# A change to a kernel

A Trainium2 kernel in raw Bass. Each change is traced through the code before it is run; then its result is given, and at the end why.

## The inputs

From the reference program:

~~~python
kernel_name = 'mk_gnn_ffn_d2_gnn_r8_45d8c4'
~~~

The reference program's inputs, by name, type and shape:

~~~text
x: float32 [6250, 256]
src: int32 [100000]
dst: int32 [100000]
edge_type_8: int32 [100000]
L0_gnn_W: float32 [8, 256, 256]
L0_gnn_attn_src: float32 [8, 32]
L0_gnn_attn_dst: float32 [8, 32]
L0_ffn_router_w: float32 [32, 256]
L0_ffn_router_b: float32 [32]
L0_ffn_W1: float32 [32, 256, 64]
L0_ffn_b1: float32 [32, 64]
L0_ffn_W2: float32 [32, 64, 256]
L0_ffn_b2: float32 [32, 256]
L1_gnn_weight: float32 [256, 256]
L1_gnn_attn_l: float32 [4, 64]
L1_gnn_attn_r: float32 [4, 64]
L1_ffn_Wr: float32 [256, 8]
L1_ffn_br: float32 [8]
L1_ffn_ln_g: float32 [8, 256]
L1_ffn_ln_b: float32 [8, 256]
L1_ffn_W1: float32 [8, 256, 1024]
L1_ffn_b1: float32 [8, 1024]
L1_ffn_W2: float32 [8, 1024, 256]
L1_ffn_b2: float32 [8, 256]
~~~

## The kernel

This version passes the check below. Parts that the changes do not touch are left out, as marked.

~~~python
import concourse.bass as bass
from concourse import mybir
from contextlib import ExitStack
F32 = mybir.dt.float32
I32 = mybir.dt.int32
F16 = mybir.dt.float16
BF16 = mybir.dt.bfloat16
ALU = mybir.AluOpType
ACT = mybir.ActivationFunctionType
AX = mybir.AxisListType
P = 128
N = 6250
D = 256
DC = D // P
NT = -(-N // P)
TAIL = N - (NT - 1) * P
NPAD = NT * P
E = 100000
R, H0, HD0 = 8, 8, 32
# ... lines 20 to 23 left out
W0 = D + H0
G = 2
GE = G * P
GROUPS0 = (E + NT * (GE - 1)) // GE + 1
SG = 4
STEPS0 = -(-GROUPS0 // SG)
ST = SG * G
# ... lines 31 to 43 left out
assert BITS ** SG <= 1 << 24 and NT <= BITS
assert STEPS % RING == 0 and WS0 == 4 and GROUPS0 <= STEPS0 * SG <= GT and GC * P >= GT
class Chain:
    def __init__(self, eng, sem):
        self.eng, self.sem, self.n = eng, sem, 0
# ... lines 49 to 52 left out
class Count:
    def __init__(self, stage, name, ahead):
        self.sem, self.ahead = stage.sem(name), ahead
    def start(self, eng):
        eng.sem_inc(self.sem, self.ahead)
    def done(self, eng, t):
        eng.wait_ge(self.sem, t + 1 + self.ahead)
    def slot(self, eng, t):
        eng.wait_ge(self.sem, t + 1)
class Landed:
    def __init__(self, stage, name, slots, dmas=1):
        self.sems, self.step = [stage.sem(f"{name}{u}") for u in range(slots)], 16 * dmas
    def start(self, eng):
        for sem in self.sems:
            eng.sem_inc(sem, self.step)
    def slot(self, eng, i, u):
        eng.wait_ge(self.sems[u], (i + 1) * self.step)
    def all(self, eng, n):
        for u, sem in enumerate(self.sems):
            eng.wait_ge(sem, ((n - u + len(self.sems) - 1) // len(self.sems) + 1) * self.step)
class Stage:
# ... lines 74 to 82 left out
    def sb(self, name, shape, dt=F32, side="left"):
        return self.ctx.enter_context(self.nc.sbuf_tensor(f"{self.name}_{name}", shape, dt, side=side))
    def banks(self, n=8):
        return [self.ctx.enter_context(self.nc.psum_tensor(f"{self.name}_bank{i}", [P, 512], F32)) for i in range(n)]
    def sem(self, name):
        self.sems.append(self.nc.alloc_semaphore(f"{self.name}_{name}"))
        return self.sems[-1]
# ... lines 90 to 97 left out
def flat(ap):
    names = " ".join("abcd"[: len(ap.shape) - 1])
    return ap.rearrange(f"p {names} -> p ({names})")
# ... lines 101 to 122 left out
class Norm:
    def __init__(self, nc, s, k, banks, known=None, work=None):
        self.nc, self.k, self.banks = nc, k, banks
# ... lines 126 to 132 stand in the diff
        self.t_ps = Count(s, "xnT_in_psum", 2)
        self.t_ok = Count(s, "xnT_ready", 2)
    def tile_stats(self, v, ch, t0, t1):
# ... lines 136 to 142 left out
    def statistics(self, v, ch):
# ... lines 144 to 150 left out
        self.xn_ok.start(v)
    def root(self, act):
        act.wait_ge(self.var_ok, 1)
        self.nc.scalar.activation(self.sd[:, :], self.var[:, :], ACT.Sqrt).then_inc(self.sd_ok, 1)
        self.t_ok.start(act)
    def normalise(self, v, t, u):
        self.t_ps.slot(v, t)
        self.nc.vector.tensor_scalar(self.xn[:, u, :], col(self.k.x, t), col(self.mean, t), col(self.rstd, t),
                                     ALU.subtract, ALU.mult).then_inc(self.xn_ok.sem, 1)
    def transpose(self, pe, t, u):
        self.xn_ok.done(pe, t)
        self.t_ok.slot(pe, t)
        for c in range(DC):
            last = self.nc.tensor.transpose(self.banks[u][:, c * P:(c + 1) * P], self.xn[:, u, c * P:(c + 1) * P], self.k.ident[:, :])
        last.then_inc(self.t_ps.sem, 1)
# ... lines 166 to 172 left out
    def lead(self, v, normalise, after):
        normalise(0, 0)
        normalise(1, 1)
        with v.Fori(0, (NT - 3) // 2) as i:
            for u in range(2):
                normalise(i * 2 + u + 2, u)
                after(i, u)
        normalise(NT - 1, 0)
# ... lines 181 to 190 stand in the diff
    ch.link(nc.vector.tensor_tensor(tmp, me, mo, ALU.subtract))
    ch.link(nc.vector.tensor_tensor(tmp, tmp, tmp, ALU.mult))
    ch.link(nc.vector.tensor_scalar(tmp, tmp, 0.25, EPS, ALU.mult, ALU.add))
# ... lines 194 to 203 left out
                                                    skip_runtime_bounds_check_because="the tables are built on the chip, within the bound")[1]
def relation_rows(nc, a, k):
    with Stage(nc, "rows") as s:
# ... lines 207 to 218 stand in the diff
        first, junk = s.sb("first_dst", [NT, NF], I32), s.sb("junk", [P, NF])
        lim, pos, pos_i = s.sb("limit", [NT, 2]), s.sb("position", [NT, 2]), s.sb("position_i", [NT, 2], I32)
        win = s.sb("window", [NT, 2, GE], I32)
        cut, need, need_i = s.sb("cut", [NT, 2]), s.sb("groups_of", [NT, 1]), s.sb("groups_of_i", [NT, 1], I32)
        bl, diag, lines = s.sb("block_line", [NT, 3]), s.sb("diagonal", [NT, 3, NT]), s.sb("block_lines", [P, 3, NT])
# ... lines 224 to 236 left out
        loaded = [s.sem(f"x_loaded{j}") for j in range(4)]
        weights = [s.sem(f"weights_loaded{j}") for j in range(2)]
# ... lines 239 to 245 stand in the diff
        node_ok, node_st, turn_ok, turn_ps, turn_free = (s.sem(n) for n in ("nodes_ready", "nodes_stored", "arrays_ready", "arrays_in_psum", "arrays_kept"))
        seen_in, mask_ok, mask_st = s.sem("node_rows_loaded"), s.sem("masks_ready"), s.sem("masks_stored")
        ends_in, gate_ok, gate_st = s.sem("ends_loaded"), s.sem("gates_ready"), s.sem("gates_stored")
# ... lines 249 to 256 stand in the diff
            eng.wait_ge(cleared, 1)
            with nc.allow_non_contiguous_dma(reason="attention vectors, one word a lane"):
                for h in range(H0):
                    p0 = h * HD0 % P
                    eng.dma_start(ablk[p0:p0 + HD0, h * HD0 // P, j * H0 + h:j * H0 + h + 1],
                                  a[name][h:h + 1, :].rearrange("a b -> b a")).then_inc(attn_in, 16)
        @block.gpsimd
        def _(pool):
# ... lines 265 to 285 left out
            for n in range(WIN0 // MC0):
# ... lines 287 to 297 left out
                parts = [(mask[:, :, 0, 1:GE], d[:, :, 1:GE], d[:, :, 0:GE - 1])] + [
                    (mask[:, :, 1 + j, 0:GE], d, d[:, :, e:e + 1].broadcast_to([P, MC0, GE])) for j, e in enumerate((0, GE - 1))]
                for j, (to, one_, other) in enumerate(parts):
                    nc.gpsimd.tensor_tensor(to, one_, other, ALU.subtract).then_inc(apart_ok, 1)
                for j, (to, one_, other) in enumerate(parts):
                    pool.wait_ge(apart_ok, 3 * n + j + 1)
                    nc.gpsimd.tensor_scalar(to, to, 0.0, None, ALU.is_equal).then_inc(mask_ok, 1)
# ... lines 305 to 308 left out
        def _(sp):
            line = lambda ap: ap.rearrange("(o e) -> o e", o=1)
# ... lines 311 to 317 stand in the diff
                load_x(1)
                sp.dma_start(k.first_s.rearrange("(t o) -> t o", o=1), a["dst"][0:NF * P].rearrange("(t p) -> t p", p=P)[:, 0:1]).then_inc(first_st, 16)
                sp.dma_start(e_row[:, :], a["src"].rearrange("(p e) -> p e", p=EP)).then_inc(edges, 16)
                sp.dma_start(e_type[:, :], a["edge_type_8"].rearrange("(p e) -> p e", p=EP)).then_inc(edges, 16)
                sp.dma_start(line(k.dst_s[0:E]), line(a["dst"])).then_inc(line_st, 16)
                sp.wait_ge(cleared, 4)
                sp.dma_start(line(k.row_s[E:]), ends_i[:, 0, :]).then_inc(line_st, 16)
                sp.dma_start(line(k.dst_s[E:]), ends_i[:, 1, :]).then_inc(line_st, 16)
                sp.wait_ge(first_st, 16)
                sp.dma_start(first[:, :], line(k.first_s).broadcast_to([NT, NF])).then_inc(first_in, 16)
                load_x(2)
                load_x(3)
                sp.wait_ge(cleared, 2)
# ... lines 331 to 397 stand in the diff
            v.wait_ge(iotas, 2)
            ch.link(nc.vector.tensor_copy(lane[:, :], iota_i[:, :]))
# ... lines 400 to 405 left out
            def stats(j):
                v.wait_ge(loaded[j], 16 if j < 3 else 32)
                for t in range(quarter[j], quarter[j + 1]):
                    last = nc.vector.bn_stats(k.stats[:, t, :], k.x[:, t, :])
                ch.link(last)
            def variance(j):
                part = slice(quarter[j], quarter[j + 1])
                moments(nc, ch, *(k.stats[:, part, i] for i in (1, 2, 4, 5)), norm.mean[:, part], norm.var[:, part], norm.tmp[:, part])
                v.sem_inc(norm.var_ok, 1)
            def scales(j):
                part = slice(quarter[j], quarter[j + 1])
                v.wait_ge(norm.sd_ok, j + 1)
                rsqrt_newton(nc, ch, norm.rstd[:, part], norm.tmp[:, part], norm.var[:, part], norm.sd[:, part])
            def edge_rows():
                v.wait_ge(edges, 32)
                ch.link(nc.vector.scalar_tensor_tensor(e_row[:, :], e_row[:, :], float(R), e_type[:, :], ALU.mult, ALU.add))
                v.sem_inc(rows_ok, 1)
            def positions():
# ... lines 424 to 431 left out
            def cuts():
# ... lines 433 to 436 left out
                ch.link(nc.vector.tensor_tensor(need[:, :], cut[:, 1:2], cut[:, 0:1], ALU.subtract))
# ... lines 438 to 442 left out
            def block_lines():
# ... lines 444 to 450 left out
            def groups():
# ... lines 452 to 461 left out
                ch.link(nc.vector.tensor_scalar(got[:, 1, :], got[:, 1, :], float(E), None, ALU.min))
                ch.link(nc.vector.tensor_tensor(got[:, 2, :], got[:, 2, :], got[:, 1, :], ALU.subtract))
# ... lines 464 to 467 left out
            def first_edges():
                v.wait_ge(first_nodes, 32)
                nc.vector.tensor_copy(ends_nf[:, :, :], ends_n[:, :, :]).then_inc(first_ok, 1)
            def keep_first():
                v.wait_ge(first_ps, 1)
# ... lines 473 to 486 stand in the diff
                    nc.vector.tensor_scalar(valid[:, c, :], lane[:, :], got[:, 2, c:c + 1], None, ALU.is_lt)
                ch.link(nc.vector.tensor_copy(turned[:, 0, :, :], g_row[:, :, :]))
            def turn1():
                ch.link(nc.vector.scalar_tensor_tensor(node[:, :, :], g_dst[:, :, :], 1.0, valid[:, :, :], ALU.add, ALU.mult))
                ch.link(nc.vector.tensor_scalar(node[:, :, :], node[:, :, :], -1.0, None, ALU.add))
                for c in range(GC):
                    nc.vector.tensor_scalar(turned[:, 1, c, :], g_dst[:, c, :], got[:, 3, c:c + 1], None, ALU.subtract)
            def turn2():
                ch.link(nc.vector.tensor_scalar(type_i[:, :, :], g_row[:, :, :], R - 1, None, ALU.bitwise_and))
                ch.link(nc.vector.tensor_tensor(turned[:, 1, :, :], turned[:, 1, :, :], valid[:, :, :], ALU.mult))
                ch.link(nc.vector.tensor_scalar(turned[:, 1, :, :], turned[:, 1, :, :], -1.0, None, ALU.add))
            def turn3():
# ... lines 499 to 502 left out
            def keep(n, j):
                to = (k.edge_row, k.minus_local, k.type_f)[n]
                v.wait_ge(turn_ps, n * G + j + 1)
                nc.vector.tensor_scalar(to[:, :].rearrange("p (g j) -> p g j", j=G)[:, :, j], bank[7][:, 0:GT], -1.0 if n == 1 else 1.0, None, ALU.mult).then_inc(turn_free, 1)
            def turn5():
# ... lines 508 to 521 left out
                ch.link(nc.vector.tensor_copy(gate[:, 3, :, 0:WK], h3(nxt[:, :])))
                ch.link(nc.vector.tensor_tensor(link[:, :], link[:, :], one[:, :], ALU.mult))
                ch.link(nc.vector.tensor_tensor(nxt[:, :], nxt[:, :], one[:, :], ALU.mult))
# ... lines 525 to 548 stand in the diff
                    pe.wait_ge(weights[r // 4], 16)
                if r >= 4:
                    pe.wait_ge(wt_free, r - 3)
                for fc in range(DC):
                    for oc in range(DC):
# ... lines 554 to 559 stand in the diff
                    o = (fc * R + r) * 2 * H0
                    for oc in range(DC):
                        last = nc.tensor.matmul(bank[6][:, o:o + 2 * H0], wn[:, r, oc, fc * P:(fc + 1) * P], ablk[:, oc, :],
                                                start=(oc == 0), stop=(oc == DC - 1))
# ... lines 564 to 597 stand in the diff
                        last = nc.tensor.transpose(bank[7][:, j * P:j * P + NT], ends_nf[:, j, :], k.ident[0:NT, 0:NT])
                    last.then_inc(first_ps, 1)
                if TURN0 <= t < TURN0 + 3 * G:
                    n, j = divmod(t - TURN0, G)
# ... lines 602 to 607 left out
def attend0(nc, a, k):
    with Stage(nc, "sum") as s:
        bank = s.banks()
        pick_b, side_b, w_b, sum_b = bank[0:2], bank[2], bank[3], bank[4:8]
        DVE, PE = mybir.EngineType.DVE, mybir.EngineType.PE
        ring = s.sb("ring", [P, RING * ST, W0])
# ... lines 614 to 617 left out
        rel, kept, part = s.sb("relation", [P, 2, ST, R]), s.sb("kept_relation", [P, ST, R * H0]), s.sb("dst_part", [P, ST, H0])
        score = s.sb("score", [P, 2, G, WK, H0])
        low, raw, seg, diff, ex = (s.sb(n, [P, GE]) for n in ("low", "raw", "segment_max", "under_max", "exp"))
        mask, gate = s.sb("masks", [P, 2, 3, MW]), s.sb("gates", [1, 2, 4, H0, K18])
        ends = s.sb("ends", [1, 2, H0, K18])
        S = H0 * K18 + 2
# ... lines 624 to 635 left out
        off_ok, far_ok, turned, picked, rel_ok, kept_ok, part_ok, scored = (s.sem(n) for n in (
            "lane_distance_ready", "distance_ready", "one_hot_T_ready", "dst_half_in_psum", "relation_ready", "relation_kept", "part_ready", "scored"))
# ... lines 638 to 676 left out
        def _(act):
            act.wait_ge(minus_ok, 1)
            def turn(n):
# ... lines 680 to 685 left out
                nc.scalar.activation(flat(hotT[:, p, :, :]), far[:, p, :], ACT.Relu, scale=-1.0, bias=k.ones[:, 0:1]).then_inc(turned, 1)
            def one_hot(m):
# ... lines 688 to 695 left out
                nc.scalar.activation(flat(hot[:, m % 3, :, :]), off[:, :], ACT.Relu, scale=-1.0, bias=k.ones[:, 0:1]).then_inc(hot_ok, 1)
            def window(w):
# ... lines 698 to 702 left out
                nc.scalar.activation(ring[:, w % 2 * WS0 * ST:(w % 2 + 1) * WS0 * ST, D:W0], w_b[:, 0:GE].rearrange("p (t h) -> p t h", h=H0), ACT.Copy).then_inc(w_ok, 1)
# ... lines 704 to 713 left out
        def _(v):
# ... lines 715 to 720 left out
            lane8 = k.iota[:, 0:R].rearrange("p (o r) -> p o r", o=1).broadcast_to([P, ST, R])
            spread = lambda t, n, w: t[:, n * ST:(n + 1) * ST].rearrange("p (t o) -> p t o", o=1).broadcast_to([P, ST, w])
            def relation(n):
                nc.vector.tensor_tensor(rel[:, n % 2, :, :], spread(k.type_f, n, R), lane8, ALU.is_equal).then_inc(rel_ok, 1)
            def keep(n):
                v.wait_ge(picked, n + 1)
                v.wait_ge(rel_ok, n + 1)
                nc.vector.tensor_tensor(kept[:, :, :].rearrange("p t (r h) -> p t r h", r=R), pick_b[n % 2][:, :].rearrange("p (t r h) -> p t r h", t=ST, r=R),
                                        rel[:, n % 2, :, :].rearrange("p t (r o) -> p t r o", o=1).broadcast_to([P, ST, R, H0]), ALU.mult).then_inc(kept_ok, 1)
            def reduce(n):
                v.wait_ge(kept_ok, n + 1)
                nc.vector.reduce_sum(part[:, :, :], kept[:, :, :].rearrange("p t (r h) -> p t h r", r=R), AX.X).then_inc(part_ok, 1)
            def add_src(n):
# ... lines 734 to 736 left out
                nc.vector.tensor_tensor(score[:, n // WS0 % 2, :, o:o + SG, :], part[:, :, :].rearrange("p (g j) h -> p j g h", j=G),
                                        ring[:, z:z + ST, D:W0].rearrange("p (g j) h -> p j g h", j=G), ALU.add).then_inc(scored, 1)
            def messages(m, half):
                v.wait_ge(w_ok, m // WS0 + 1)
                t0 = m % RING * ST + half * ST // 2
                to = ring[:, t0:t0 + ST // 2, 0:D].rearrange("p t (h d) -> p t h d", h=H0)
                o = (m % WS0 * ST + half * ST // 2) * H0
                by = w_b[:, o:o + ST // 2 * H0].rearrange("p (t h o) -> p t h o", t=ST // 2, o=1).broadcast_to([P, ST // 2, H0, HD0])
                nc.vector.tensor_tensor(to, to, by, ALU.mult).then_inc(msg_ok, 1)
            def add(g, b):
# ... lines 747 to 749 left out
                nc.vector.tensor_tensor(col(k.acc, b), sum_b[g % SG][:, 0:W0], col(k.acc, b), ALU.add).then_inc(added, 1)
            def leaky(w):
                v.wait_ge(score_ps, w + 1)
                nc.vector.tensor_scalar(low[:, :], side_b[:, 0:GE], 0.2, None, ALU.mult).then_inc(low_ok, 1)
                v.wait_ge(low_ok, w + 1)
                nc.vector.tensor_tensor(raw[:, :], side_b[:, 0:GE], low[:, :], ALU.max).then_inc(raw_ok, 1)
# ... lines 756 to 776 left out
            def new_top(w):
# ... lines 778 to 780 left out
                nc.vector.tensor_tensor(drop[:, :], carry[:, 0, 0, :], top[:, :], ALU.subtract).then_inc(drop_ok, 1)
# ... lines 782 to 784 left out
            def under_max(w):
# ... lines 786 to 789 left out
                nc.vector.tensor_tensor(diff[:, :], raw[:, :], seg[:, :], ALU.subtract).then_inc(diff_ok, 1)
# ... lines 791 to 793 left out
            def rescale(w, b):
# ... lines 795 to 799 left out
                to = col(k.acc, b)
# ... lines 801 to 929 left out
class Route:
# ... lines 931 to 937 left out
        experts, top, self.bank = self.K, self.top, bank
# ... lines 939 to 943 left out
        self.work = s.sb("work", [P, NT, K])
# ... lines 945 to 959 left out
    def choose(self, v, ch, t0=0, t1=NT):
# ... lines 961 to 963 left out
        logits, work, at = self.logits[:, t0:t1, :], self.work[:, t0:t1, :], self.at[:, t0:t1]
# ... lines 965 to 1028 left out
        self.low = s.sb("slot_lanes", [P, tiles])
# ... lines 1030 to 1072 left out
def moe0(nc, a, k):
    with Stage(nc, "moe0") as s:
        bank = s.banks()
        CH, AHEAD, XN = 7, 4, 8
# ... lines 1077 to 1088 left out
        y, xi, xT = (space[:, j * 4:(j + 1) * 4, :] for j in range(3))
# ... lines 1090 to 1092 left out
        xn, xnT = space[:, 0:XN, :], space[:, XN:XN + 2, :]
# ... lines 1094 to 1099 left out
        router, loaded, loaded_b, rw_ps, rw_ok = (s.sem(n) for n in ("router_loaded", "weights_loaded", "biases_loaded", "router_in_psum", "router_ready"))
        x_in = [s.sem(f"x_loaded{u}") for u in range(AHEAD)]
        dve, mean_ok, node_ok, stat_ok, var_ok, sd_ok = (s.sem(n) for n in ("dve", "mean_ready", "x_ready", "stats_ready", "var_ready", "sd_ready"))
        xn_ok, t_ps, t_ok, lg_ps, lg_ok = (s.sem(n) for n in ("xn_ready", "xnT_in_psum", "xnT_ready", "logits_in_psum", "logits_ready"))
# ... lines 1104 to 1108 left out
        x_ok, h_ps, h_ok, ht_ps, ht_ok, y_ps, y_add, y_ok = (Count(s, n, 4) for n in (
# ... lines 1110 to 1129 left out
        def _(sp):
# ... lines 1131 to 1140 left out
            for c in range(CHUNKS):
# ... lines 1142 to 1146 left out
                for t in range(c * CH, (c + 1) * CH):
                    sp.wait_ge(xn_ok, t + 1)
# ... lines 1149 to 1151 left out
            sp.dma_start(flat(b2[:, :, :]), v.broadcast_to([P, v.shape[1]])).then_inc(loaded_b, 16)
# ... lines 1153 to 1158 left out
        def _(act):
            act.dma_start(rw_n[:, :], a["L0_ffn_router_w"]).then_inc(router, 16)
            act.dma_start(rb[:, :], a["L0_ffn_router_b"].rearrange("(o e) -> o e", o=1).broadcast_to([P, E0])).then_inc(router, 16)
            for c in range(DC):
                act.dma_start(w1[:, c, :, :], a["L0_ffn_W1"][:, c * P:(c + 1) * P, :].rearrange("e p h -> p e h")).then_inc(loaded, 16)
            v = a["L0_ffn_b1"].rearrange("e h -> (e h)").rearrange("(o n) -> o n", o=1)
            act.dma_start(flat(b1[:, :, :]), v.broadcast_to([P, v.shape[1]])).then_inc(loaded, 16)
            for c in range(CHUNKS):
# ... lines 1167 to 1169 left out
                for t in range(c * CH, (c + 1) * CH):
                    act.wait_ge(t_ps, t + 1)
                    if t >= 2:
                        act.wait_ge(lg_ps, t - 1)
                    nc.scalar.activation(xnT[:, t % 2, :], bank[t % 2][:, 0:D], ACT.Copy).then_inc(t_ok, 1)
# ... lines 1175 to 1177 left out
            def columns(t, u):
                x_ps.done(act, t)
                nc.scalar.activation(xT[:, u, :], bank[2 * u + 1][:, D:2 * D], ACT.Copy).then_inc(x_ok.sem, 1)
# ... lines 1181 to 1192 left out
        def _(v):
# ... lines 1194 to 1212 left out
            def normalise(t):
                if t >= XN:
                    v.wait_ge(t_ps, t - XN + 1)
                    v.wait_ge(written[t % XN], 16 * (t // XN))
                nc.vector.tensor_scalar(xn[:, t % XN, :], k.x[:, t, :], mean[:, t:t + 1], rstd[:, t:t + 1], ALU.subtract, ALU.mult).then_inc(xn_ok, 1)
# ... lines 1218 to 1259 left out
            v.wait_ge(loaded, 3 * 16)
            v.wait_ge(loaded_b, 2 * 16)
            all_written(v)
            with v.Fori(0, T // 4) as i:
                e = registers(nc, mybir.EngineType.DVE, route.expert[0:1, bass.ds(i * 4, 4)], E0 - 1)
                for u in range(4):
                    h_ps.done(v, i * 4 + u)
                    nc.vector.tensor_tensor(hid[:, u, 0:F0], bank[2 * u][:, 0:F0], col(b1, e[u]), ALU.add).then_inc(h_ok.sem, 1)
# ... lines 1268 to 1272 left out
        def _(pe):
# ... lines 1274 to 1278 left out
            def rows_turned(t):
                pe.wait_ge(xn_ok, t + 1)
                if t >= 2:
                    pe.wait_ge(t_ok, t - 1)
                for c in range(DC):
                    last = nc.tensor.transpose(bank[t % 2][:, c * P:(c + 1) * P], xn[:, t % XN, c * P:(c + 1) * P], k.ident[:, :])
                last.then_inc(t_ps, 1)
            def product(t):
                n, j = divmod(t, CH)
                pe.wait_ge(t_ok, t + 1)
# ... lines 1289 to 1302 left out
            pe.wait_ge(loaded, 3 * 16)
# ... lines 1304 to 1306 left out
            def turn(i, slot):
                u = slot % 4
                pe.wait_ge(tile_in[slot], (i + 1) * 16)
# ... lines 1310 to 1312 left out
            def four(n, i, half):
                e = registers(nc, mybir.EngineType.PE, route.expert[0:1, bass.ds(n, 4)], E0 - 1)
                for u in range(4):
# ... lines 1316 to 1319 left out
                    last.then_inc(h_ps.sem, 1)
# ... lines 1321 to 1335 left out
class Weights:
# ... lines 1337 to 1343 left out
        self.w1 = [s.sb(f"w1_{n}", [P, DC, E1 * F1], F16) for n in ("high", "low")]
# ... lines 1345 to 1354 left out
    def load(self, sp, n):
        if n >= 3:
            sp.wait_ge(self.low_ok, n - 2)
        _, to, src = self.part(n)
        sp.dma_start(to, src).then_inc(self.staged[n % 3], 16)
    def high(self, act, n):
        to, src, _ = self.part(n)
        act.wait_ge(self.staged[n % 3], 16 * (n // 3 + 1))
        self.nc.scalar.activation(to()[0], src, ACT.Copy, scale=WS).then_inc(self.high_ok, 1)
    def low(self, v, n):
        to, src, _ = self.part(n)
        v.wait_ge(self.high_ok, n + 1)
        high, low = to()
        self.nc.vector.scalar_tensor_tensor(low, src, WS, high, ALU.mult, ALU.subtract).then_inc(self.low_ok, 1)
PIECES, AHEAD = 2 * E1, 3
def attend1(nc, a, k):
    with Stage(nc, "gnn1") as s:
        bank = s.banks()
        CH, SLOTS, SETS = 7, 8, 4
# ... lines 1374 to 1376 left out
        xn, xT = s.sb("xn", [P, 2, D]), s.sb("xnT", [P, 2, D])
# ... lines 1378 to 1385 left out
        loaded, cleared, wt_ps, wt_ok, v_ps, v_ok = (s.sem(n) for n in ("weights_loaded", "cleared", "wT_in_psum", "wT_ready", "v_in_psum", "v_ready"))
        brought = [s.sem(f"expert_rows_gathered{u}") for u in range(SLOTS)]
        node_ok, stat_ok, var_ok, sd_ok, dve = (s.sem(n) for n in ("x_summed", "stats_ready", "var_ready", "sd_ready", "dve"))
        xn_ok, t_ps, t_ok, xt_ps = (s.sem(n) for n in ("xn_ready", "xnT_in_psum", "xnT_ready", "products_in_psum"))
        g_ok, stored = s.sem("rows_ready"), [s.sem(f"rows_stored{u}") for u in range(SLOTS)]
        tables = s.sem("tables_written")
        arrived = [s.sem(f"arrived{g}") for g in range(SETS)]
        used, al_ok, ex_ok, x_ok = s.sem("gathered_used"), s.sem("alpha_ready"), s.sem("exp_ready"), s.sem("x_ready")
# ... lines 1394 to 1413 left out
        def _(pool):
# ... lines 1415 to 1422 left out
            for n in range(GROUPS + 1):
                if n >= SETS:
                    pool.wait_ge(used, n - SETS + 1)
# ... lines 1426 to 1430 left out
        def _(sp):
            sp.dma_start(w[:, :, 0:D], a["L1_gnn_weight"].rearrange("(c p) o -> p c o", p=P)).then_inc(loaded, 16)
            sp.wait_ge(cleared, 1)
            with nc.allow_non_contiguous_dma(reason="short vectors onto partitions"):
                for j, name in enumerate(("L1_gnn_attn_r", "L1_gnn_attn_l")):
                    for h in range(H1):
                        p0 = h * HD1 % P
                        sp.dma_start(ablk[p0:p0 + HD1, h * HD1 // P, j * H1 + h:j * H1 + h + 1],
                                     a[name][h:h + 1, :].rearrange("a b -> b a")).then_inc(loaded, 16)
# ... lines 1440 to 1443 left out
            for t in range(NT):
                sp.wait_ge(g_ok, t + 1)
                sp.dma_start(k.g_tab[t * P:(t + 1) * P, :], g[:, t % SLOTS, :]).then_inc(stored[t % SLOTS], 16)
                sp.dma_start(k.l_tab[t * P:(t + 1) * P, :], g[:, t % SLOTS, D + H1:W]).then_inc(stored[t % SLOTS], 16)
            for u in range(SLOTS):
                sp.wait_ge(stored[u], 32 * ((NT - u + SLOTS - 1) // SLOTS))
# ... lines 1450 to 1472 left out
        def _(act):
            def root(c):
                part = slice(c * CH, (c + 1) * CH)
                act.wait_ge(var_ok, c + 1)
                nc.scalar.activation(sd[:, part], var[:, part], ACT.Sqrt).then_inc(sd_ok, 1)
            def keep(t):
                act.wait_ge(t_ps, t + 1)
                if t >= 2:
                    act.wait_ge(xt_ps, t - 1)
                nc.scalar.activation(xT[:, t % 2, :], bank[t % 2][:, 0:D], ACT.Copy).then_inc(t_ok, 1)
            def emit(t):
                act.wait_ge(xt_ps, t + 1)
                if t >= SLOTS:
                    act.wait_ge(stored[t % SLOTS], 32 * (t // SLOTS))
                nc.scalar.activation(g[:, t % SLOTS, :], bank[2 + t % 2][:, 0:W], ACT.Copy).then_inc(g_ok, 1)
# ... lines 1488 to 1497 left out
            def keep1(t):
# ... lines 1499 to 1501 left out
                nc.scalar.activation(xT[:, t % 2, :], bank[t % 2][:, 0:D], ACT.Copy).then_inc(t1_ok, 1)
            def row(t):
# ... lines 1504 to 1506 left out
                nc.scalar.activation(out1[:, t % RING2, 0:D], xn1[:, t % RING2, :], ACT.Identity, scale=rstd2[:, (c + 1) % 2, 1, i:i + 1], bias=off2[:, t:t + 1]).then_inc(row_ok, 1)
# ... lines 1508 to 1531 left out
        def _(v):
# ... lines 1533 to 1549 left out
            def normalise(t):
                if t >= 2:
                    v.wait_ge(t_ps, t - 1)
                nc.vector.tensor_scalar(xn[:, t % 2, :], k.x[:, t, :], mean[:, t:t + 1], rstd[:, t:t + 1], ALU.subtract, ALU.mult).then_inc(xn_ok, 1)
# ... lines 1554 to 1559 left out
            v.wait_ge(wt_ps, 1)
# ... lines 1561 to 1651 left out
            for c, (t0, t1) in enumerate(parts):
                part, half = slice(t0, t1), min(t0 + 4, t1)
# ... lines 1654 to 1698 left out
        def _(pe):
# ... lines 1700 to 1731 left out
            def turn1(t):
# ... lines 1733 to 1759 left out
XS, WS, HS = 64.0, 256.0, 64.0
def experts1(nc, a, k):
    with Stage(nc, "moe1") as s:
        bank = s.banks()
        Q = MC // 2
        route, DVE, PE, SC = k.route1, mybir.EngineType.DVE, mybir.EngineType.PE, mybir.EngineType.Activation
# ... lines 1766 to 1772 left out
        xh = [s.sb(f"x_{n}", [P, 2, DC, B1], F16) for n in ("high", "low")]
        hg = s.sb("hidden", [P, Q, 2 * B1])
        hh = [s.sb(f"hidden_{n}", [P, 2, MC, B1], F16) for n in ("high", "low")]
# ... lines 1776 to 1782 left out
        h_ps, hg_ok, hs_ok = Count(s, "hidden_in_psum", Q), Count(s, "hidden_ready", Q), Count(s, "hidden_split", Q)
# ... lines 1784 to 1819 left out
        def _(act):
# ... lines 1821 to 1826 left out
            def scale(t, u):
# ... lines 1828 to 1832 left out
            def turn(t, u, e):
                x_ps.done(act, t)
                xs_ok.slot(act, t)
                for c in range(DC):
                    last = nc.scalar.activation(xe[:, u, c, :], bank[4 + u][:, c * B1:(c + 1) * B1], ACT.Identity,
                                                scale=col(lg[:, c, :], e), bias=col(lb[:, c, :], e))
                last.then_inc(xe_ok.sem, 1)
            def gelu(t, u, e):
                for q in range(Q):
                    h_ps.done(act, Q * t + q)
                    hs_ok.slot(act, Q * t + q)
                    for m in range(2):
                        last = nc.scalar.activation(hg[:, q, m * B1:(m + 1) * B1], bank[q][:, m * B1:(m + 1) * B1], ACT.Gelu,
                                                    scale=1.0 / (XS * WS), bias=col(b1[:, :, 2 * q + m], e))
# ... lines 1847 to 1862 left out
        def _(v):
# ... lines 1864 to 1892 left out
            def split_h(t, u):
                for q in range(Q):
# ... lines 1895 to 1897 left out
                    f, high, low = hg[:, q, :], *(flat(part[:, u, 2 * q:2 * q + 2, :]) for part in hh)
# ... lines 1899 to 1918 left out
        def _(pe):
# ... lines 1920 to 1928 left out
            passes = ((0, 0), (0, 1), (1, 0))
# ... lines 1930 to 1987 left out
        k.iota, k.ident, k.before, k.ones = (s.sb(n, [P, P]) for n in ("iota", "ident", "before", "ones"))
# ... lines 1989 to 1998 left out
                k.dst_half = g.sb("dst_half", [P, NT, R * H0])
# ... lines 2000 to 2029 left out
~~~

## The check

Each version is built for the chip and then run in the instruction-level simulator with its race detector on. The run must end, and the outputs must be finite and agree with the reference within bounds. A version can fail by a data race, a semaphore race, a deadlock, NaN or inf, wrong values, a read of memory that it has not written, or a refusal by the build. The simulator fills memory that was never written with NaN and refuses most reads of bytes that still belong to an earlier tile.

## Change 1, to the kernel above

~~~diff
--- before.py
+++ after.py
@@ -126,7 +126,6 @@
         self.mean, self.rstd = known or (s.sb("mean", [P, NT]), s.sb("rstd", [P, NT]))
         self.tmp, self.var, self.sd = (s.sb(n, [P, NT]) for n in ("tmp", "var", "sd"))
         self.xn = s.sb("xn", [P, 2, D]) if work is None else work[:, 0:2, :]
-        self.xT = s.sb("xnT", [P, 2, D]) if work is None else work[:, 2:4, :]
         self.dve = s.sem("dve")
         self.var_ok, self.sd_ok = s.sem("var_ready"), s.sem("sd_ready")
         self.xn_ok = Count(s, "xn_ready", 2)
@@ -181,10 +180,6 @@
         after((NT - 3) // 2, 0)
         after((NT - 3) // 2, 1)
         after((NT - 1) // 2, 0)
-    def keep(self, act, t, u, used):
-        self.t_ps.done(act, t)
-        used.slot(act, t)
-        self.nc.scalar.activation(self.xT[:, u, :], self.banks[u][:, 0:D], ACT.Copy).then_inc(self.t_ok.sem, 1)
 def moments(nc, ch, me, ve, mo, vo, mean, var, tmp):
     ch.link(nc.vector.tensor_tensor(tmp, me, mo, ALU.add))
     ch.link(nc.vector.tensor_scalar(mean, tmp, 0.5, None, ALU.mult))
@@ -207,12 +202,18 @@
         bank = s.banks()
         norm = Norm(nc, s, k, bank[0:2])
         EP, EL = 125, E // 125
-        NF, TURN0 = E // P, 18
+        NF, TURN0 = E // P, 22
         iota_i, col_i = s.sb("iota_i", [P, GE], I32), s.sb("col_i", [P, 1], I32)
         lane = s.sb("lane", [P, GE])
         wn = s.sb("w_natural", [P, R, DC, D])
         ablk = s.sb("attn_blocks", [P, DC, 2 * H0])
-        wx, wd = s.sb("w_rows", [P, DC, R, W0]), s.sb("w_dst", [P, DC, R * H0])
+        HW, CW = R * W0, R * W0 + R * H0
+        PW = 2 * (-(-CW // 10))
+        pieces = [(o, min(o + PW, CW)) for o in range(0, CW, PW)]
+        NP = len(pieces)
+        assert NP == 5 and pieces[-1][0] < HW and PW <= 512
+        wcat = [s.sb(f"w_{n}", [P, DC, CW], F16) for n in ("high", "low")]
+        xh = [s.sb(f"xnT_{n}", [P, 2, D], F16) for n in ("high", "low")]
         hb = s.sb("h_rows", [P, 2, R, W0])
         ends_i, ends_f = s.sb("line_end_i", [1, 2, 2 * GE], I32), s.sb("row_zero", [1, GE])
         e_row, e_type = (s.sb(n, [EP, EL], I32) for n in ("edge_rows", "edge_type"))
@@ -239,7 +240,8 @@
         quarter = [0, 6, 18, 33, NT]
         attn_in, edges, rows_ok, line_st, first_st, first_in = (s.sem(n) for n in (
             "attn_vectors_loaded", "edges_loaded", "edge_rows_ready", "lines_stored", "first_stored", "first_loaded"))
-        wt_ps, wt_free, v_ps, v_ok, wx_ok = (s.sem(n) for n in ("wT_in_psum", "wT_bank_free", "v_in_psum", "v_ready", "w_rows_ready"))
+        wt_ps, wt_hi, wt_free, v_ps, v_hi, v_ok = (s.sem(n) for n in ("wT_in_psum", "wT_high", "wT_split", "v_in_psum", "v_high", "v_split"))
+        x_hi = s.sem("xnT_high")
         pos_ok, wins, need_ok, start_ps, diag_ok, lines_ps = (s.sem(n) for n in (
             "positions_ready", "windows_gathered", "groups_counted", "starts_in_psum", "diagonals_ready", "lines_in_psum"))
         at_ok, grouped, block_st, block_in = s.sem("edges_of_groups"), s.sem("groups_gathered"), s.sem("blocks_stored"), s.sem("blocks_loaded")
@@ -249,8 +251,14 @@
         first_nodes, first_ok, first_ps = s.sem("first_edges_loaded"), s.sem("first_edges_ready"), s.sem("first_edges_in_psum")
         ends_n, ends_nf = (b[0:NT, 0:2 * P].rearrange("t (j p) -> t j p", j=2) for b in (first, junk))
         apart_ok = s.sem("differences_ready")
-        h_ps, h_ok = Count(s, "h_in_psum", 4), Count(s, "h_kept", 4)
-        d_ps, d_ok = Count(s, "dst_half_in_psum", 2), Count(s, "dst_half_kept", 1)
+        h_ps, h_ok = Count(s, "h_in_psum", NP), Count(s, "h_kept", NP)
+        d_ok = Count(s, "dst_half_kept", 1)
+        def w_turned(n, r):
+            return (wcat[n][:, :, r * W0:r * W0 + D], bank[2 + r % 4][:, :].rearrange("p (c o) -> p c o", c=DC))
+        def v_turned(n, i):
+            c, j = divmod(i, 2)
+            to = wcat[n][:, c, HW:CW].rearrange("p (r h) -> p r h", r=R) if j else wcat[n][:, c, 0:HW].rearrange("p (r w) -> p r w", r=R)[:, :, D:W0]
+            return to, bank[6][:, 0:DC * R * 2 * H0].rearrange("p (c r j h) -> p c r j h", c=DC, r=R, j=2)[:, c, :, j, :]
         stored = Landed(s, "h_rows_stored", 2)
         block = s.block()
         def vectors(eng, j, name):
@@ -311,7 +319,7 @@
             def load_x(j):
                 t0, t1 = quarter[j], min(quarter[j + 1], NT - 1)
                 sp.dma_start(k.x[:, t0:t1, :], a["x"][t0 * P:t1 * P, :].rearrange("(t p) f -> p t f", p=P)).then_inc(loaded[j], 16)
-            vectors(sp, 0, "L0_gnn_attn_src")
+            stored.start(sp)
             for j in range(2):
                 sp.dma_start(wn[:, j * R // 2:(j + 1) * R // 2], a["L0_gnn_W"][j * R // 2:(j + 1) * R // 2].rearrange("r (c p) f -> p r c f", p=P)).then_inc(weights[j], 16)
             with nc.allow_non_contiguous_dma(reason="the first edge of each run of 128, attention vectors"):
@@ -331,67 +339,74 @@
                 sp.dma_start(k.x[0:TAIL, NT - 1, :], a["x"][(NT - 1) * P:N, :]).then_inc(loaded[3], 16)
                 sp.wait_ge(cleared, 5)
                 sp.dma_start(k.node_tab[0:1, :], ends_f[:, :]).then_inc(node_st, 16)
-                stored.start(sp)
                 for t in range(NT):
-                    sp.wait_ge(h_ok.sem, 8 * t + 8 + 4)
+                    sp.wait_ge(h_ok.sem, NP * t + NP + NP)
                     sp.dma_start(rows(k.h_tab.rearrange("(n r) o -> n (r o)", r=R), t * P, P), flat(hb[:, t % 2, :, :])).then_inc(stored.sems[t % 2], 16)
                     if t == 1:
                         sp.wait_ge(rows_ok, 1)
                         sp.dma_start(k.row_s[0:E].rearrange("(p e) -> p e", p=EP), e_row[:, :]).then_inc(line_st, 16)
-                    if t == 8:
+                    if t == 10:
                         sp.wait_ge(at_ok, 1)
                         sp.dma_start(k.block_tab.rearrange("(c p) -> p c", p=P), blk[:, :]).then_inc(block_st, 16)
-                    if t == 10:
+                    if t == 12:
                         sp.wait_ge(block_st, 16)
                         sp.dma_start(blk_row[:, :], line(k.block_tab)).then_inc(block_in, 16)
-                    if t == 4:
+                    if t == 5:
                         sp.wait_ge(pos_ok, 1)
                         for j, name in enumerate(("dst", "src")):
                             sp.dma_start(ends_n[:, j, :], a[name][0:NPAD].rearrange("(t p) -> t p", p=P)).then_inc(first_nodes, 16)
-                    if t == 16:
+                    if t == 19:
                         sp.wait_ge(node_ok, 1)
                         sp.dma_start(k.node_tab[1:1 + GC * P, :].rearrange("(c p) e -> p c e", p=P), node[:, :, :]).then_inc(node_st, 16)
                         sp.dma_start(k.local_tab.rearrange("(c p) e -> p c e", p=P), local16[:, :, :]).then_inc(node_st, 16)
-                    if t == 19:
+                    if t == 23:
                         sp.wait_ge(node_st, 48)
                         nt = k.node_tab[1:1 + GT, :].rearrange("(w g) e -> w g e", g=WK)
                         sp.dma_start(fst[:, :], nt[:, :, 0]).then_inc(ends_in, 16)
                         sp.dma_start(lst[:, :], nt[:, :, GE - 1]).then_inc(ends_in, 16)
                         sp.dma_start(prv[:, :], k.node_tab[0:GT, :].rearrange("(w g) e -> w g e", g=WK)[:, :, GE - 1]).then_inc(ends_in, 16)
-                    if t == 36:
+                    if t == 43:
                         sp.wait_ge(gate_ok, 1)
                         sp.dma_start(k.gate_tab.rearrange("w j h c -> w (j h c)"), gate[:, :, :, :].rearrange("w j h c -> w (j h c)")).then_inc(gate_st, 16)
                 stored.all(sp, NT)
                 sp.wait_ge(gate_st, 16)
         @block.scalar
         def _(act):
+            act.dma_start(k.x[:, 0:quarter[1], :], a["x"][0:quarter[1] * P, :].rearrange("(t p) f -> p t f", p=P)).then_inc(loaded[0], 16)
+            vectors(act, 0, "L0_gnn_attn_src")
             vectors(act, 1, "L0_gnn_attn_dst")
-            act.dma_start(k.x[:, 0:quarter[1], :], a["x"][0:quarter[1] * P, :].rearrange("(t p) f -> p t f", p=P)).then_inc(loaded[0], 16)
-            for r in range(R):
-                act.wait_ge(wt_ps, r + 1)
-                nc.scalar.activation(wx[:, :, r, 0:D], bank[2 + r % 4][:, :].rearrange("p (c o) -> p c o", c=DC), ACT.Copy).then_inc(wt_free, 1)
-            act.wait_ge(v_ps, 1)
-            got_v = bank[6][:, 0:DC * R * 2 * H0].rearrange("p (c r j h) -> p c r j h", c=DC, r=R, j=2)
-            for c in range(DC):
-                nc.scalar.activation(wx[:, c, :, D:W0], got_v[:, c, :, 0, :], ACT.Copy).then_inc(v_ok, 1)
-                nc.scalar.activation(wd[:, c, :].rearrange("p (r h) -> p r h", r=R), got_v[:, c, :, 1, :], ACT.Copy).then_inc(v_ok, 1)
             def root(j):
                 part = slice(quarter[j], quarter[j + 1])
                 act.wait_ge(norm.var_ok, j + 1)
                 nc.scalar.activation(norm.sd[:, part], norm.var[:, part], ACT.Sqrt).then_inc(norm.sd_ok, 1)
-            root(0)
-            norm.t_ok.start(act)
             h_ok.start(act)
-            norm.keep(act, 0, 0, d_ps)
+            for r in range(R):
+                if r == 4:
+                    root(0)
+                act.wait_ge(wt_ps, r + 1)
+                to, got_w = w_turned(0, r)
+                nc.scalar.activation(to, got_w, ACT.Copy, scale=WS).then_inc(wt_hi, 1)
+            def keep(t):
+                norm.t_ps.done(act, t)
+                if t >= 2:
+                    act.wait_ge(h_ps.sem, NP * t)
+                nc.scalar.activation(xh[0][:, t % 2, :], bank[t % 2][:, 0:D], ACT.Copy, scale=XS).then_inc(x_hi, 1)
+            keep(0)
+            act.wait_ge(v_ps, 1)
+            for i in range(4):
+                to, got_v = v_turned(0, i)
+                nc.scalar.activation(to, got_v, ACT.Copy, scale=WS).then_inc(v_hi, 1)
             for t in range(NT):
                 if t in (3, 10, 16):
                     root((3, 10, 16).index(t) + 1)
                 if t + 1 < NT:
-                    norm.keep(act, t + 1, (t + 1) % 2, d_ps)
+                    keep(t + 1)
                 stored.slot(act, t // 2, t % 2)
-                for r in range(R):
-                    h_ps.done(act, t * R + r)
-                    nc.scalar.activation(hb[:, t % 2, r, :], bank[2 + r % 4][:, 0:W0], ACT.Copy).then_inc(h_ok.sem, 1)
+                line_ = flat(hb[:, t % 2, :, :])
+                for q, (o0, o1) in enumerate(pieces):
+                    h_ps.done(act, t * NP + q)
+                    o1 = min(o1, HW)
+                    nc.scalar.activation(line_[:, o0:o1], bank[2 + q][:, 0:o1 - o0], ACT.Copy, scale=1.0 / (XS * WS)).then_inc(h_ok.sem, 1)
         @block.vector
         def _(v):
             ch = Chain(v, norm.dve)
@@ -473,14 +488,36 @@
                 for j, to in enumerate((k.dst_i, k.src_i)):
                     nc.vector.tensor_copy(to[:, :], bank[7][:, j * P:j * P + NT]).then_inc(first_ok, 1)
                 v.wait_ge(first_ok, 3)
+            def w_low(r):
+                v.wait_ge(wt_hi, r + 1)
+                to, got_w = w_turned(1, r)
+                nc.vector.scalar_tensor_tensor(to, got_w, WS, w_turned(0, r)[0], ALU.mult, ALU.subtract).then_inc(wt_free, 1)
+            def v_low(i):
+                v.wait_ge(v_hi, i + 1)
+                to, got_v = v_turned(1, i)
+                nc.vector.scalar_tensor_tensor(to, got_v, WS, v_turned(0, i)[0], ALU.mult, ALU.subtract).then_inc(v_ok, 1)
+            def x_low(t):
+                v.wait_ge(x_hi, t + 1)
+                nc.vector.scalar_tensor_tensor(xh[1][:, t % 2, :], bank[t % 2][:, 0:D], XS, xh[0][:, t % 2, :], ALU.mult, ALU.subtract).then_inc(norm.t_ok.sem, 1)
+            norm.xn_ok.start(v)
+            norm.t_ok.start(v)
+            d_ok.start(v)
             stats(0)
             variance(0)
+            for r in range(4):
+                w_low(r)
             scales(0)
-            norm.xn_ok.start(v)
-            d_ok.start(v)
+            norm.normalise(v, 0, 0)
+            norm.normalise(v, 1, 1)
+            for r in range(4, R):
+                w_low(r)
+            x_low(0)
+            for i in range(4):
+                v_low(i)
             def half(t):
-                d_ps.done(v, t)
-                nc.vector.tensor_copy(k.dst_half[:, t, :], bank[6][:, 0:R * H0]).then_inc(d_ok.sem, 1)
+                h_ps.done(v, t * NP + NP - 1)
+                o = HW - pieces[-1][0]
+                nc.vector.tensor_scalar(k.dst_half[:, t, :], bank[6][:, o:o + R * H0], 1.0 / (XS * WS), None, ALU.mult).then_inc(d_ok.sem, 1)
             def turn0():
                 v.wait_ge(grouped, 16 * 2 * GC)
                 for c in range(GC):
@@ -525,24 +562,26 @@
                 ch.link(nc.vector.tensor_copy(gate[:, 0, :, 1:WK + 1], h3(link[:, :])))
                 ch.link(nc.vector.tensor_copy(gate[:, 1, :, 1:WK + 1], h3(nxt[:, :])))
                 v.sem_inc(gate_ok, 1)
-            turns_at = {1: edge_rows, 2: positions, 3: cuts, 5: block_lines, 7: groups, 9: turn0, 11: turn1, 13: turn2, 15: turn3, 26: first_edges, 28: keep_first, 32: turn5}
+            turns_at = {1: edge_rows, 2: positions, 4: cuts, 7: block_lines, 9: groups, 12: turn0, 14: turn1, 16: turn2, 18: turn3, 32: first_edges, 34: keep_first, 39: turn5}
             stats_at = {0: (stats, 1), 1: (variance, 1), 3: (scales, 1), 6: (stats, 2), 8: (variance, 2), 10: (scales, 2),
                         12: (stats, 3), 14: (variance, 3), 16: (scales, 3)}
-            norm.normalise(v, 0, 0)
-            norm.normalise(v, 1, 1)
             for t in range(NT):
+                if t + 1 < NT:
+                    x_low(t + 1)
                 if t + 2 < NT:
                     norm.normalise(v, t + 2, t % 2)
-                half(t)
                 if t in stats_at:
                     stage, j = stats_at[t]
                     stage(j)
                 if t in turns_at:
                     turns_at[t]()
+                half(t)
                 if TURN0 <= t < TURN0 + 3 * G:
                     keep(*divmod(t - TURN0, G))
         @block.tensor
         def _(pe):
+            norm.t_ps.start(pe)
+            h_ps.start(pe)
             pe.wait_ge(consts, 1)
             for r in range(R):
                 if r % 4 == 0:
@@ -554,6 +593,7 @@
                         last = nc.tensor.transpose(bank[2 + r % 4][:, fc * D + oc * P:fc * D + (oc + 1) * P],
                                                    wn[:, r, oc, fc * P:(fc + 1) * P], k.ident[:, :])
                 last.then_inc(wt_ps, 1)
+            norm.transpose(pe, 0, 0)
             pe.wait_ge(attn_in, 16 * 2 * H0)
             for fc in range(DC):
                 for r in range(R):
@@ -564,34 +604,29 @@
             last.then_inc(v_ps, 1)
             pe.wait_ge(v_ok, 4)
             pe.wait_ge(wt_free, R)
-            norm.t_ps.start(pe)
-            h_ps.start(pe)
-            d_ps.start(pe)
+            passes = ((0, 0), (0, 1), (1, 0))
             def product(t, u):
                 norm.t_ok.done(pe, t)
-                for r in range(R):
-                    h_ok.slot(pe, t * R + r)
-                    for c in range(DC):
-                        last = nc.tensor.matmul(bank[2 + r % 4][:, 0:W0], norm.xT[:, u, c * P:(c + 1) * P], wx[:, c, r, :],
-                                                start=(c == 0), stop=(c == DC - 1))
+                for q, (o0, o1) in enumerate(pieces):
+                    h_ok.slot(pe, t * NP + q)
+                    if q == NP - 1:
+                        d_ok.slot(pe, t)
+                    for n, (pw, px) in enumerate(passes):
+                        for c in range(DC):
+                            last = nc.tensor.matmul(bank[2 + q][:, 0:o1 - o0], xh[px][:, u, c * P:(c + 1) * P], wcat[pw][:, c, o0:o1],
+                                                    start=(n == 0 and c == 0), stop=(n == 2 and c == DC - 1))
                     last.then_inc(h_ps.sem, 1)
-                d_ok.slot(pe, t)
-                for c in range(DC):
-                    last = nc.tensor.matmul(bank[6][:, 0:R * H0], norm.xT[:, u, c * P:(c + 1) * P], wd[:, c, :],
-                                            start=(c == 0), stop=(c == DC - 1))
-                last.then_inc(d_ps.sem, 1)
-            norm.transpose(pe, 0, 0)
             for t in range(NT):
                 if t + 1 < NT:
                     norm.transpose(pe, t + 1, (t + 1) % 2)
                 product(t, t % 2)
-                if t == 4:
+                if t == 5:
                     pe.wait_ge(need_ok, 1)
                     nc.tensor.matmul(bank[7][0:NT, 0:1], k.before[0:NT, 0:NT], need[:, :], start=True, stop=True).then_inc(start_ps, 1)
-                if t == 6:
+                if t == 8:
                     pe.wait_ge(diag_ok, 1)
                     nc.tensor.matmul(bank[7][:, 8:8 + 3 * NT], k.ones[0:NT, :], diag[:, :, :].rearrange("p j b -> p (j b)"), start=True, stop=True).then_inc(lines_ps, 1)
-                if t == 27:
+                if t == 33:
                     pe.wait_ge(first_ok, 1)
                     pe.wait_ge(turn_free, 3 * G)
                     for j in range(2):
~~~

### Trace

1. Hunks, in order.
- `Norm`: `self.xT` and `Norm.keep` are removed.
- `TURN0` goes from 18 to 22. `wx`, `wd` give way to F16 `wcat[0..1]` `[P, DC, CW]`, F16 `xh[0..1]` and `pieces`.
- Semaphores: `wt_hi`, `v_hi`, `x_hi` added; `wx_ok`, `d_ps` removed; `h_ps`, `h_ok` run `NP` ahead. `w_turned` names banks 2 to 5, `v_turned` bank 6.
- SP: `vectors(sp, ...)` leaves, `stored.start` moves up, the `h_ok` wait changes, side jobs move to t = 5, 10, 12, 19, 23, 43.
- ScalarE: x load first, both `vectors` calls, high halves, a local `keep`, five piece copies per tile from banks 2 to 6.
- VectorE: `w_low`, `v_low`, `x_low`; `half` reads bank 6 behind `h_ps`; new `turns_at`.
- TensorE: starts moved up, earlier `transpose(0)`, three passes per piece, side jobs at t = 5, 8, 33.

2. Shapes. `W0` = 264, `HW` = 2112, `CW` = 2176, `PW` = 2 × 218 = 436. Pieces start at 0, 436, 872, 1308, 1744; the last ends at 2176, 432 wide. The assert holds. In bank 6, columns 0:368 are row data and `o` = 2112 − 1744 = 368 puts the dst half at 368:432, exactly what the matmul writes.

3. Space. Removed: 16896 + 512 + 2048 = 19456 bytes per partition. Added: 2 × 8704 + 2 × 1024 = 19456. No growth. The semaphore count rises by one.

4. Names and operands. `WS` and `XS` are module constants, bound before any function that uses them runs. Any other user of `Norm.xT` or `Norm.keep` would be in lines left out. Each `scalar_tensor_tensor` takes one PSUM tensor and one SBUF tensor, within the limit of one PSUM input. All F16 writes go to SBUF; the matmuls take F16 on both sides and write F32 banks. Coverage of `wcat[n]`: `w_turned` fills `r*264 : r*264+256`, `v_turned` with j = 0 fills the eight columns after, j = 1 fills 2112:2176, for both c. `pe.wait_ge(v_ok, 4)` and `pe.wait_ge(wt_free, R)` precede the first product, and each low half waited on its high half.

5. Values. The passes give high·high, w high·x low, w low·x high, scaled back by 1/16384. Normalised x times 64 stays far under the F16 limit; the weights times 256 overflow only above magnitude 255. `start` is set once per piece and each piece owns a bank, so no group clears another's bits.

6. Removed waits. `vectors(sp, ...)` carried `wait_ge(cleared, 1)` ahead of SP's loads, and the ScalarE x load now precedes that wait too. The `ablk` writers keep it. The tail tile load still has `sp.wait_ge(cleared, 2)`. What each clear covers is in lines left out. `attn_in` still gets 16 DMAs, 256.

7. Weight banks. PE at r = 4 waits `wt_free` ≥ 1, which is `w_low(0)`, itself behind `wt_hi` ≥ 1. ScalarE and VectorE read bank 2 + r%4 in turn; ScalarE's read for r + 4 comes after the PE rewrite. These banks are ordered.

8. `xh` and banks 0, 1. `h_ps` is 5 + 5(t+1) after `product(t)`. `keep(2)` waits 10, the end of `product(0)`; `keep(25)` waits 125, the end of `product(23)`; `keep(48)` waits 240, `product(46)`. Each is the last reader of that slot. `x_low(t)` follows `x_hi` ≥ t+1. `t_ok` starts at 2, so `t_ok.slot(pe, t)` at t+1 means `x_low(t-2)` has finished with the bank, and `t_ok.done` at t+3 means `x_low(t)`. Both hold through t = 48.

9. Piece banks against PE. `h_ok.slot(pe, 5t+q)` waits 5t+q+1, reached by the copy of tile t−1, piece q: for t = 1, q = 0 that is 6, the first copy. `d_ok.slot(pe, t)` at q = 4 waits for `half(t-1)`. SP waits 5t+10, all five copies of tile t; the last is 250 = 5 + 245. `stored.slot` guards `hb`. The writes are closed.

10. Can the prologue stall? VectorE: `variance(0)`, `w_low(0..3)`, `scales(0)`. ScalarE runs `root(0)` at r = 4, after four high copies and with `var_ok` already raised. `normalise(1)` needs `t_ps` ≥ 2, given at PE's start. Then `transpose(0)`, `keep(0)`, `x_low(0)`, `v_ps`, `v_hi`, `v_ok` follow in one direction, without a cycle.

11. Can the loop stall? `scales(1)` at VectorE t = 3 needs ScalarE's `root(1)` at its t = 3, which needs `product(2)`, hence `x_low(2)` and `half(1)`, both earlier. Side jobs by name: `cuts` 4, PE 5, `block_lines` 7, PE 8, `groups` 9, SP 10; `turn3` 18, SP 19; `first_edges` 32, PE 33, `keep_first` 34; `turn5` 39, SP 43. Each consumer is later than its producer. Some of their inner waits and most of GpSimd's are left out.

12. Bank 6 in the prologue: do two engines read it together? ScalarE issues four copies `activation(to, got_v, ...)` behind only `act.wait_ge(v_ps, 1)`. `v_low(0)` waits `v_hi` ≥ 1 and reads `bank[6]` on all 128 partitions. Nothing holds ScalarE's copies i = 1, 2, 3 against it. Copy 1 starts as copy 0 ends, the moment `v_low(0)` is released if VectorE has finished `x_low(0)`. So `v_low(0..2)` are unordered with ScalarE's later reads of the same bank and quadrants. In the old code ScalarE alone read bank 6 here.

13. Bank 6 in the loop. ScalarE: `h_ps.done(act, t*NP + 4)` then reads `bank[6][:, 0:368]`. VectorE: `h_ps.done(v, t * NP + NP - 1)` then reads `bank[6][:, 368:432]`. Both wait for the same value: 10 at t = 0, 130 at t = 24, 250 at t = 48. `half` has no wait on `h_ok`, and the copy has none on `d_ok`. A side path? `x_low(t+1)` before `half(t)` orders it only after `keep(t+1)`, which precedes tile t's copies on ScalarE. The pair is unordered on all 49 trips. The Trainium skill, "PSUM — Partial Sum Buffer", states that any two of the three engines on one bank and quadrant at once collide, ScalarE read against VectorE read included and at disjoint columns too, and that guarding must be by bank rather than address. Whether the simulator's detector reports a read against a read, the Trainium skill does not say.

14. Weighing. Build, space, coverage, counts and progress close on printed lines. The fault left is the pair of unordered ScalarE and VectorE reads of bank 6, met first at `v_low(0)` against the second `v_hi` copy, and again at every `half(t)`. The lack of ordering holds on every schedule; only its detection is uncertain, since the accesses are reads only. The forecast is a PSUM bank conflict on bank 6, with a pass as the alternative if only writes are tracked.

Verdict before the run: it fails with a data race (chance of passing: 36 in 100).

### Result

The version failed with a data race.

~~~text
PsumBankConflict: PSUM bank conflict (core 0): DVE READ(rows_bank6) and the earlier Activation READ(rows_bank6) both use PSUM bank 6, partitions 0-31, and nothing orders them: the earlier instruction is Activation instruction #31 and engine DVE is only synchronized with Activation instructions through #28.
Prior Instruction I-408 : ACT Activation out=[dt.float16@rows_w_high_set+4288:[[4352, 128], [1, 64]]] in=[dt.float32@rows_bank6_set+136:[[512, 128], [16, 8], [1, 8]], 0, 256, 0] func=ActivationFunctionType.Copy  update:S[rows_v_high]++1
Current Instruction I-1173 : DVE TensorScalarPtr wait:S[rows_v_high]>=1 out=[dt.float16@rows_w_low_set+256:[[4352, 128], [264, 8], [1, 8]]] in=[dt.float32@rows_bank6_set:[[512, 128], [16, 8], [1, 8]], 256, dt.float16@rows_w_high_set+256:[[4352, 128], [264, 8], [1, 8]]] op0=AluOpType.mult reverse0=False op1=AluOpType.subtract reverse1=False apply_transpose=False is_tensor_scalar_addr=False is_scalar_tensor_tensor=True is_tensor_tensor_scan=False negate_second_output=False  update:S[rows_v_split]++1
~~~

## Trying a fix

Steps 12 and 13 already found this fault. Activation #31, I-408, updates `rows_v_high` from bank 6; I-1173 is `v_low(0)`, whose wait for 1 orders only Activation through #28. Step 13's loop pair, `half(t)` against piece 4's copy, needs the same cure.

~~~diff
--- before.py
+++ after.py
@@ -494,5 +494,5 @@
                 nc.vector.scalar_tensor_tensor(to, got_w, WS, w_turned(0, r)[0], ALU.mult, ALU.subtract).then_inc(wt_free, 1)
             def v_low(i):
-                v.wait_ge(v_hi, i + 1)
+                v.wait_ge(v_hi, 4)
                 to, got_v = v_turned(1, i)
                 nc.vector.scalar_tensor_tensor(to, got_v, WS, v_turned(0, i)[0], ALU.mult, ALU.subtract).then_inc(v_ok, 1)
@@ -517,4 +517,5 @@
             def half(t):
                 h_ps.done(v, t * NP + NP - 1)
+                h_ok.done(v, t * NP + NP - 1)
                 o = HW - pieces[-1][0]
                 nc.vector.tensor_scalar(k.dst_half[:, t, :], bank[6][:, o:o + R * H0], 1.0 / (XS * WS), None, ALU.mult).then_inc(d_ok.sem, 1)
~~~

`v_low` now starts after all four ScalarE reads, and `half(t)` waits for `h_ok` at 5t + 10, piece 4's copy. The next ScalarE read of bank 6 follows TensorE's `d_ok` wait, hence `half(t)`. Tile t's copies need only VectorE work before `half(t)` on printed lines, so no cycle appears; the last wait, 250, is reached. Left-out side jobs or a hidden later fault remain the risk. Chance of passing: 83 in 100.

The patched version passed the check.

The run confirms that both waits together clear the check (not run on a chip). The patch cures the fault and adds no order beyond what the bank rule asks. It gives up the overlap of `v_low` with the later `v_hi` copies and of `half(t)` with the last piece copy. The added `h_ok` wait makes the `h_ps` wait in `half` redundant. No run tested the loop's line alone, so its need rests on the code.

## Why change 1 failed

The deciding rule comes from the Trainium skill, "PSUM — Partial Sum Buffer": two engines must not use one bank and quadrant at once, even as two reads of different columns. Before the change ScalarE alone read bank 6 in the prologue, and in the loop VectorE alone did, while ScalarE kept to banks 0 to 5. On a chip, reads that overlap in time raise a collision error and mostly return wrong data, by that page.

The trace in hindsight. The forecast was right. Step 12 decided it, and step 13 supplied the rule. One detail of step 14 does not match the message: "against the second `v_hi` copy". The second copy is also unordered, but the one reported is the fourth, i = 3, with input offset 136 = 128 + 8. The result settles the doubt of steps 13 and 14: the detector does report a read against a read. No run reported step 13's loop pair; the patched version orders it as well. Step 10 says that `root(0)` finds `var_ok` already raised. No line orders `variance(0)` before ScalarE's four high copies, so `root(0)` may have to wait for it; `variance(0)` needs none of those copies, so no cycle follows. Steps 4, 6 and 11 rested partly on left-out lines and said so, so step 14 claims too much when it says that build and progress "close on printed lines".

To carry over. When a change adds a second engine reading or writing a PSUM bank, check that each of its accesses is ordered, before or after, against every access the first engine makes to that bank and quadrant, not just against the one that produced its operand; read against read at different columns counts.
